# A change to a kernel

A Trainium2 kernel in raw Bass. Each change is traced through the code before it is run; then its result is given, and at the end why.

## The inputs

The reference program's inputs, by name, type and shape:

~~~text
L0_attn_hidden_states: float32 [2, 512, 256]
L0_attn_Wq: float32 [256, 256]
L0_attn_Wk: float32 [256, 64]
L0_attn_Wv: float32 [256, 64]
L0_attn_Wo: float32 [256, 256]
L0_ffn_w_gate_up: float32 [2048, 256]
L0_ffn_w_down: float32 [256, 1024]
L1_attn_W_in: float32 [768, 256]
L1_attn_b_in: float32 [768]
L1_attn_W_out: float32 [256, 256]
L1_attn_b_out: float32 [256]
L1_ffn_router_w: float32 [256, 8]
L1_ffn_gate_w: float32 [8, 256, 512]
L1_ffn_up_w: float32 [8, 256, 512]
L1_ffn_down_w: float32 [8, 512, 256]
~~~

## The kernel

This version passes the check below. Parts that the changes do not touch are left out, as marked.

~~~python
from contextlib import ExitStack
import numpy as np
import concourse.bass as bass
from concourse import mybir
ALU = mybir.AluOpType
ACT = mybir.ActivationFunctionType
F32 = mybir.dt.float32
BF16 = mybir.dt.bfloat16
F32R = mybir.dt.float32r
I32 = mybir.dt.int32
AX = mybir.AxisListType.X
P = 128
B, S, D = 2, 512, 256
TOK = B * S
NT = TOK // P
TB = S // P
KD = D // P
# ... lines 18 to 20 left out
INTER = 1024
NI = INTER // P
E, EI = 8, 512
KE = EI // P
EW = 2 * KD * EI + KE * D
MT = TOK // P + E - 1
SLOTS = MT * P
SPLIT = 3
WARM_UP = 18
ROWS_WARM, TILE_WARM = 4, 8
NSTACK = 6
KS = NSTACK * HD
KM = KS + SPLIT
RW = D + 4
TOKEN_COL, PROB_COL = D, D + 1
XR = TOK // P
# ... lines 37 to 42 stand in the diff
UNITS = B * KVH
STEPS = UNITS * TB
ROT = D // 2
def const_columns():
    widths = [("ident", P), ("before", P), ("ones", P), ("cos0", TB * 8), ("sin0e", TB * 4), ("sin0o", TB * 4),
              ("cos1", TB * ROT), ("sin1e", TB * ROT // 2), ("sin1o", TB * ROT // 2),
              ("desc", E), ("full", NT), ("lower", E * E), ("tile_id", MT), ("token", NT)]
    at, out = 0, {}
    for name, w in widths:
        out[name] = (at, w)
        at += w
    return out, at
def constants():
    cols, width = const_columns()
    c = np.zeros((P, width), np.float32)
    def put(name, a):
        lo, w = cols[name]
        c[:, lo:lo + w] = np.asarray(a, np.float32).reshape(-1, w) if np.asarray(a).size != w else np.ravel(a)
    def angles(dim):
        inv = (np.float32(1.0) / np.float32(10000.0) ** (np.arange(0, dim, 2, dtype=np.float32) / np.float32(dim)))
        pos = np.arange(S, dtype=np.float32)
        f = (pos[:, None] * inv[None, :]).astype(np.float32)
        return f.reshape(TB, P, dim // 2).transpose(1, 0, 2)
    p = np.arange(P)
    put("ident", np.eye(P))
    put("before", (p[:, None] < p[None, :]).astype(np.float32))
    put("ones", np.ones((P, P)))
    a = angles(HD // 2)
    put("cos0", np.repeat(np.cos(a), 2, axis=-1).reshape(P, -1))
    put("sin0e", -np.sin(a).reshape(P, -1))
    put("sin0o", np.sin(a).reshape(P, -1))
    a = angles(ROT)
    put("cos1", np.repeat(np.cos(a), 2, axis=-1).reshape(P, -1))
    put("sin1e", -np.sin(a).reshape(P, -1))
    put("sin1o", np.sin(a).reshape(P, -1))
    e = np.arange(E)
    put("desc", E - e)
# ... lines 80 to 86 stand in the diff
    r.view(np.int32)[:, TOKEN_COL] = TOK
    return r
SCORES_OF = ((0, 4), (4, 9), (9, 13), (13, 16))
STACK_ORDER = (8, 0, 1, 9, 2, 3, 4, 5, 6, 7)
SLACK, AHEAD = 2, 16
class Clock:
    PE = {"prob": .22, "score": .22, "values": .9, "stack_T": .45, "gate": .65, "up": .65, "down": .43, "heads_norm": .43, "max_rows": .22,
          "attn_T": .43, "wo": 1.7, "wo_half": 1.7, "rows_T": .43, "logits": 3.4}
    AFTER = .07
    ROWS_MOVED = 3.7
    def __init__(self):
        self.now = {"pe": 0., "act": 0., "dve": 0.}
        self.done = {}
    def needs(self, item):
        kind = item[0]
# ... lines 102 to 109 left out
        if kind in ("gate", "up", "down"):
            bank = {"gate": "bank6", "up": "bank7"}.get(kind, "bank" + str(6 + item[1] % 2))
# ... lines 112 to 116 left out
        if kind in ("stack_T", "attn_T", "wo", "rows_T", "logits"):
            return [("misc",)]
        return []
    def start(self, item):
        return max([self.now["pe"]] + [self.done.get(k, 0.) for k in self.needs(item)])
    def other(self, engine, time, what, since=0.):
        self.now[engine] = max(self.now[engine], since + self.AFTER) + time
        self.done[what] = self.now[engine] + self.AFTER
    def run(self, item):
        kind = item[0]
        if kind in self.PE:
# ... lines 128 to 147 left out
        elif kind in ("heads_norm", "wo"):
            self.other("dve", {"heads_norm": .8, "wo": 1.3}[kind], ("misc",), t)
        elif kind in ("stack_T", "attn_T", "rows_T", "logits"):
            self.other("act", {"stack_T": .9, "logits": .1}.get(kind, .48), ("misc",), t)
# ... lines 152 to 155 left out
        elif kind in ("slots", "norm_sums", "norm_root"):
            self.other("dve", {"slots": .55, "norm_sums": 1.2, "norm_root": .7}[kind], (kind,))
def attention_plan():
    fill = []
    for b in range(B):
# ... lines 161 to 165 left out
    total = sum(cost[f[0]] for f in fill)
    spent = 0
    after = {}
# ... lines 169 to 173 left out
    for n, (to, of) in enumerate(((3, 0), (4, 0), (5, 1))):
# ... lines 175 to 185 left out
    last = B - 1
# ... lines 187 to 222 left out
    def put(item, pace):
        while fill and (spent < pace - SLACK or spent < pace + AHEAD and clock.start(item) > clock.now["pe"] + 0.1
                        and clock.start(fill[0]) < clock.start(item) - 0.1):
            clock.run(fill[0])
            emit()
        clock.run(item)
        plan.append(item)
    for n in range(STEPS):
# ... lines 231 to 235 left out
        for hh in range(GR):
            pace = start + (total - start) * (GR * n + hh + 1) / (GR * STEPS)
# ... lines 238 to 246 left out
                items.append(("max_parts", u + 1))
            for item in items + after.pop((n, hh), []):
                put(item, pace)
    while fill:
        emit()
    plan += [("values", STEPS - 1)] + end
    assert not after
    return plan
def side_work(i):
    return {0: [("norm", 1)], 1: [("sum", 1)], 2: [("branch", 2)], 3: [("branch", 3)]}.get(i, [])
def two_gated_blocks(nc, x_in, wqkv_in, wo_in, wgu_in, wdn_in, win_in, bin_in, wout_in, bout_in,
                     router_in, experts_in, const_in, empty_in, out):
    cols, cwidth = const_columns()
# ... lines 260 to 266 stand in the diff
        def sem(name):
            return ctx.enter_context(nc.semaphore(name))
        def two_views(name, shape, parts):
            with nc.sbuf_tensor(name, shape, F32) as whole:
                pass
            assert sum(words for words, _ in parts) == int(np.prod(shape[1:]))
            return [whole] + [sb(f"{name}_{n}", [P, words], dt) for n, (words, dt) in enumerate(parts)]
        x = sb("x", [P, NT, D])
        xn, x_high0, w_high_rest = two_views("xn", [P, NT, RW], [(TB * RW, F32R), (TB * RW, F32R)])
        xnT, x_low_words = two_views("xnT", [P, KD, TOK], [(KD * TOK, F32R)])
        gx = sb("gx", [P, NT, D])
        Wm, _, x_high1, _ = two_views("experts", [P, E * EW], [(QK_AT, F32), (KD * S, F32R), (E * EW - QK_AT - KD * S, F32)])
        Sa, _, w_low_words, _ = two_views("shared", [P, 10240], [(WGU_AT, F32), (2 * KD * INTER, F32R), (10240 - WGU_AT - 2 * KD * INTER, F32)])
        late, w_high_words = two_views("late_weights", [P, 3 * INTER], [(3 * INTER, F32R)])
        wl0 = sb("wl0", [P, 1280])
        win = late[:, 0:6 * D].rearrange("p (k n) -> p k n", k=KD)
        wout = late[:, 6 * D:8 * D].rearrange("p (k n) -> p k n", k=KD)
        bin_b = late[:, 8 * D:11 * D]
        bout_b = late[:, 11 * D:12 * D]
# ... lines 286 to 291 left out
        xsT = sb("xsT", [P, 2, D])
# ... lines 293 to 296 left out
        smi = sb("smi", [P, NT], I32)
        tile_e = sb("tile_e", [P, MT], I32)
        tiles_n = sb("tiles_n", [P, 1], I32)
# ... lines 300 to 304 left out
        def slot_row(i, lo=0, hi=RW):
            a = i % XR
            if a < 3:
                return xs[:, a, lo:hi]
            return late[:, (a - 3) * RW + lo:(a - 3) * RW + hi]
# ... lines 310 to 324 left out
        qs = in_experts(8192).bitcast(BF16).rearrange("p (b h s) -> p b h s", b=B, h=HEADS)
        ks = in_experts(2048).bitcast(BF16).rearrange("p (b h s) -> p b h s", b=B, h=KVH)
        hT = in_experts(NI * S).rearrange("p (i s) -> p i s", i=NI)
        assert at[0] == QK_AT
        qk = in_experts(NT * QKH * HD).rearrange("p (j n) -> p j n", j=NT)
        vaug = in_experts(NT * KVH * VW).rearrange("p (j g c) -> p j g c", j=NT, g=KVH)
        an = in_experts(TB * D).rearrange("p (t n) -> p t n", t=TB)
        anT = in_experts(KD * S).rearrange("p (k s) -> p k s", k=KD)
        oTs = xs[:].rearrange("p a n -> p (a n)")[:, 0:S]
        mrow = in_experts(512).bitcast(BF16).rearrange("p (a s) -> p a s", a=2)
        late_expert = at[0] // EW
        stack_words = in_experts(TB * QKH * KS // 2)
        stack = stack_words.bitcast(BF16).rearrange("p (n c) -> p n c", c=KS)
        probs = Sa[:, 0:4096].rearrange("p (a h s) -> p a h s", a=2, h=GR)
        wgu = Sa[:, WGU_AT:WGU_AT + 2 * KD * INTER].rearrange("p (k n) -> p k n", k=KD)
        wdn = Sa[:, 8192:10240].rearrange("p (i n) -> p i n", i=NI)
        rot_a = gx[:, 0:5, :].rearrange("p a b -> p (a b)")
# ... lines 342 to 349 stand in the diff
        ytanh = bin_b[:, 2 * D:3 * D]
        squares = wl0[:, 1024:1280]
        hm = wl0[:, 0:1024].rearrange("p (a n) -> p a n", a=2)
        def w_high(k, lo, hi):
            if (k, lo // INTER) == (KD - 1, 1):
                return w_high_rest[:, lo - INTER:hi - INTER]
            return w_high_words[:, 2 * INTER * k + lo:2 * INTER * k + hi]
        def w_low(k, lo, hi):
            return w_low_words[:, 2 * INTER * k + lo:2 * INTER * k + hi]
        def x_high(b, k):
            return (x_high1 if b else x_high0)[:, S * k:S * k + S]
        def x_low(b, k):
            return x_low_words[:, TOK * k + S * b:TOK * k + S * b + S]
        weight_pieces = [(k, INTER * half) for half in range(2) for k in range(KD)]
        ps = ctx.enter_context(nc.psum_tensor("ps", [P, 8, 512], F32))
        misc = ps[:, 5, :]
        miscb = misc.bitcast(BF16)
        x_in_s = [sem(f"x_loaded{b}") for b in range(B)]
        names = ("acol_psum acol_ready act_step attn_T_ready bias_added branch_free branch_psum branch_ready "
                 "const_loaded cos1 counts down_ready down_tanh dve_step e_down e_gate e_gated e_h e_tanh e_up "
# ... lines 370 to 388 stand in the diff
            return u // KVH, u % KVH, r // TB, r % TB
        bank_use = {}
        uses = {2: 0, 3: 0, 6: 0, 7: 0}
        misc_use = {}
        end_bank = {("attn_T", B - 1, 1): 2, ("wo", B - 1, 0): 0, ("wo", B - 1, 1): 1, ("rows_T", B - 1, 0): 0, ("rows_T", B - 1, 1): 1,
                    ("logits", B - 1): 2}
        end_use = {it: n for n, it in enumerate(end_bank)}
        for it in plan:
            if it in end_bank:
                continue
            if it[0] in ("gate", "up") and it[2] == 0:
                b_ = (2 if it[1] == 2 else 6) + int(it[0] == "up")
            elif it[0] == "down" and it[2] == 0:
# ... lines 402 to 431 left out
        def tiles_from(eng, n_tiles, i, tile, drain):
            if i == MT:
                drain(i)
                return
            with eng.If(n_tiles > i):
                tile(i)
                tiles_from(eng, n_tiles, i + 1, tile, drain)
            with eng.Else():
                drain(i)
        def place_in_stack(a, h0=0, h1=QKH):
            return stack.rearrange("p (j h) c -> p j h c", j=TB)[:, :, h0:h1, HD * a:HD * a + HD]
        def prepare(b, stage, eng, ops, chain):
# ... lines 444 to 455 left out
            if stage == 0:
                eng.wait_ge(s["qk_copied"], 2 * (b + 1))
# ... lines 458 to 460 left out
                ops.tensor_tensor(ta, rot, angle("cos0", 8, [P, TB, QKH, 8]), ALU.mult)
                ops.tensor_tensor(tbp[:, :, :, :, 0], pair[:, :, :, :, 1], angle("sin0e", 4, shape4), ALU.mult)
                chain(ops.tensor_tensor(tbp[:, :, :, :, 1], pair[:, :, :, :, 0], angle("sin0o", 4, shape4), ALU.mult))
                chain(ops.tensor_tensor(rot, ta, tb, ALU.add))
# ... lines 465 to 479 left out
        def inverse_root(j0, j1, stage, ops, chain):
            v, y, t = st1[:, 0, j0:j1], st1[:, 4, j0:j1], st1[:, 1, j0:j1]
            if stage == 0:
                chain(ops.tensor_scalar(y.bitcast(I32), v.bitcast(I32), -0.5, float(0x5F3759DF), ALU.mult, ALU.add))
            else:
                chain(ops.tensor_tensor(t, y, y, ALU.mult))
                if ops is nc.gpsimd:
                    chain(ops.tensor_tensor(t, t, v, ALU.mult))
                    chain(ops.tensor_scalar(t, t, -0.5, 1.5, ALU.mult, ALU.add))
                    chain(ops.tensor_tensor(y, y, t, ALU.mult))
                else:
                    chain(ops.scalar_tensor_tensor(t, t, -0.5, v, ALU.mult, ALU.mult))
                    chain(ops.scalar_tensor_tensor(y, t, 1.5, y, ALU.add, ALU.mult))
# ... lines 493 to 498 left out
        def _(sp):
            sp.dma_start(x[:, 0:TB, :], x_in[:, 0:TB, :]).then_inc(x_in_s[0], 16)
            sp.dma_start(cst[:, 0:early_c], const_in[:, 0:early_c]).then_inc(s["const_loaded"], 16)
            sp.dma_start(wqkv, wqkv_in).then_inc(s["wqkv_loaded"], 16)
            sp.dma_start(x[:, TB:NT, :], x_in[:, TB:NT, :]).then_inc(x_in_s[1], 16)
            sp.dma_start(wgu, wgu_in).then_inc(s["wgu_loaded"], 16)
            sp.dma_start(wdn, wdn_in).then_inc(s["wdn_loaded"], 16)
            sp.dma_start(wo, wo_in).then_inc(s["wo_loaded"], 16)
            sp.dma_start(cst[:, early_c:cwidth], const_in[:, early_c:cwidth]).then_inc(s["late_loaded"], 16)
            sp.dma_start(router[:], router_in).then_inc(s["late_loaded"], 16)
            sp.dma_start(xs_dram.rearrange("(i p) d -> p i d", p=P),
                         empty_in.rearrange("p (o d) -> p o d", o=1).to_broadcast([P, MT, RW])).then_inc(s["slots_emptied"], 16)
            for u in range(UNITS):
                b, g = divmod(u, KVH)
                sp.wait_ge(s["misc_free"], misc_use[("max_rows", u)] + 1)
                for part in range(SPLIT):
                    sp.dma_start(qs[KS + part:KS + part + 1, b, GR * g:GR * g + GR, :],
                                 mrow[GR * part:GR * part + GR, u % 2, :]).then_inc(row_sem[u % 2], 16)
            sp.wait_ge(s["up_ready"], B * NI)
            for dst, src in ((win, win_in), (wout, wout_in), (bin_b, bin_in.partition_broadcast(P)), (bout_b, bout_in.partition_broadcast(P))):
                sp.dma_start(dst, src).then_inc(s["layer1_loaded"], 16)
            def expert_here(e):
                sp.wait_ge(exp_loaded[e], 16)
                sp.sem_inc(s["experts_here"], 1)
            def load_rows(i):
                sp.dma_start(slot_row(i), xs_dram[P * i:P * i + P, :]).then_inc(x_sem[i % XR], 16)
            sp.wait_ge(s["wo_ready"], B * TB // 2)
            for e in range(E):
                if e == late_expert:
                    sp.wait_ge(s["qT_psum"], KD)
                    sp.wait_ge(s["ksum_sq"], 1)
# ... lines 530 to 535 stand in the diff
                        load_rows(i)
                    for a in range(FIRST_EXPERTS):
# ... lines 538 to 561 stand in the diff
            pool.wait_ge(s["vone"], 1)
            nc.gpsimd.memset(vaug[:, :, :, HD:HD + 1], 1.0).then_inc(s["vone"], 1)
            pool.wait_ge(s["vone"], 2)
            nc.gpsimd.memset(ks[KS:P, :, :, :], 1.0).then_inc(s["vone"], 1)
            pool.wait_ge(s["vone"], 3)
            def lower_weights(piece):
                k, lo = weight_pieces[piece]
                pool.wait_ge(s["w_high_ready"], piece + 1)
                w = wgu[:, k, lo:lo + INTER]
                nc.gpsimd.tensor_tensor(w_low(k, lo, lo + INTER), w, w_high(k, lo, lo + INTER).bitcast(F32), ALU.subtract).then_inc(s["w_low_ready"], 1)
            def lower_rows(b):
                for k in range(KD):
                    pool.wait_ge(s["x_high_ready"], KD * b + k + 1)
                    pool.wait_ge(s["qkv_psum"], TB * (b + 1))
                    xk = xnT[:, k, S * b:S * b + S]
                    nc.gpsimd.tensor_tensor(x_low(b, k), xk, x_high(b, k).bitcast(F32), ALU.subtract).then_inc(s["x_low_ready"], 1)
# ... lines 578 to 590 left out
            def key_times_value(b):
                pool.wait_ge(s["rope_q"], b + 1)
                nc.gpsimd.tensor_tensor(kv[:, TB * b:TB * b + TB, :], qkv1[b][:, :, D:2 * D], qkv1[b][:, :, 2 * D:3 * D], ALU.mult
                                        ).then_inc(s["kv_ready"], 1)
            pool.wait_ge(s["qkv1_copied"], 1)
            pool.wait_ge(s["layer1_loaded"], 64)
            nc.gpsimd.tensor_tensor(qkv1[0][:, 1, :], qkv1[0][:, 1, :], bin_b, ALU.add).then_inc(s["bias_added"], 1)
            pool.wait_ge(s["bias_added"], 1)
            key_times_value(0)
            key_norms(0, pool, nc.gpsimd, chain)
            pool.sem_inc(s["norm_ready"], 1)
            pool.wait_ge(s["slots"], 1)
            pool.wait_ge(s["slots_emptied"], 16)
            pool.wait_ge(s["rows_norm"], 2 * NT)
            for j in range(NT):
                nc.gpsimd.indirect_dma_start(
# ... lines 607 to 630 stand in the diff
            def chain(ins):
                steps[0] += 1
                ins.then_inc(s["act_step"], 1)
                act.wait_ge(s["act_step"], steps[0])
            def apply_norm(b):
                act.wait_ge(s["std_ready"], B + b + 1)
                act.wait_ge(s["up_ready"], NI)
                for j in range(TB * b, TB * b + TB):
                    nc.scalar.activation(xn[:, j, 0:D], x[:, j, :], ACT.Identity, scale=st1[:, 4, j:j + 1], bias=st1[:, 5, j:j + 1]
                                         ).then_inc(s["rows_norm"], 1)
            for k in range(KD):
                act.wait_ge(s["xnT_psum"], k + 1)
                nc.scalar.activation(xnT[:, k, 0:S], ps[:, k, :], ACT.Copy).then_inc(s["xnT_ready"], 1)
            def projections(b):
                lo = 4 - 4 * b
                act.wait_ge(s["qkv_psum"], TB * (b + 1))
                for c in range(2):
                    nc.scalar.activation(qk[:, TB * b + 2 * c:TB * b + 2 * c + 2, :], ps[:, lo + 2 * c:lo + 2 * c + 2, 0:QKH * HD],
                                         ACT.Copy).then_inc(s["qk_copied"], 1)
# ... lines 650 to 655 left out
            def round_rows(b, k):
                act.wait_ge(s["xnT_ready"], KD * (b + 1))
                nc.scalar.activation(x_high(b, k), xnT[:, k, S * b:S * b + S], ACT.Copy).then_inc(s["x_high_ready"], 1)
# ... lines 659 to 665 left out
            act.wait_ge(s["xnT_psum"], B * KD)
# ... lines 667 to 671 left out
            def key_squares(b):
                for j in range(TB * b, TB * b + TB):
                    act.wait_ge(s["rope_q"], b + 1)
                    chain(nc.scalar.activation(squares, qkv1[b][:, j % TB, D:2 * D], ACT.Square, accum_out=st1[:, 2, j:j + 1]))
                nc.scalar.activation(st1[:, 3, TB * b:TB * b + TB], st1[:, 2, TB * b:TB * b + TB], ACT.Copy).then_inc(s["ksum_sq"], 1)
            for it in plan:
                kind = it[0]
                if kind == "qkv1" and it[1:] == (1, 2):
                    act.wait_ge(s["qkv1_psum"], 2)
                    act.wait_ge(s["stack_T"], 10 * B)
                    nc.scalar.activation(qkv1[0][:, 1, :], qkv1_bank(1).rearrange("p a n -> p (a n)")[:, 0:3 * D], ACT.Copy
                                         ).then_inc(s["qkv1_copied"], 1)
# ... lines 684 to 686 left out
                elif kind == "prob":
                    _, n, hh = it
                    act.wait_ge(s["prob_ready"], 4 * n + hh + 1)
# ... lines 690 to 701 left out
                elif kind == "norm_apply" and it[1] < B - 1:
# ... lines 703 to 720 left out
                elif kind == "down" and it[2] == NI - 1:
# ... lines 722 to 727 left out
                    nc.scalar.activation(gated[:, j % 2, 0:D], ps[:, 6 + j % 2, 0:D], ACT.Tanh, scale=0.25).then_inc(s["down_tanh"], 1)
# ... lines 729 to 741 left out
            def q_copy(n):
                b, k = divmod(n, KD)
                act.wait_ge(s["qT_psum"], n + 1)
                nc.scalar.activation(xnT[:, k, S * b:S * b + S], ps[:, q_bank[n], :], ACT.Copy).then_inc(s["qT_ready"], 1)
            def xsT_copy(i):
                act.wait_ge(s["xs_T"], i + 1)
                if i >= 2:
                    act.wait_ge(s["e_up"], i - 1)
                nc.scalar.activation(xsT[:, i % 2, :], ps[:, 4, 0:D], ACT.Copy).then_inc(s["xsT_ready"], 1)
# ... lines 751 to 755 left out
            def result_tanh(k):
                act.wait_ge(s["y_half"], k + 1)
                if k:
                    act.wait_ge(s["y_ready"], k)
                nc.scalar.activation(ytanh, ysb[:, k % 2, :], ACT.Tanh).then_inc(s["y_tanh"], 1)
            def tile(i):
# ... lines 762 to 767 left out
                if i + 1 < MT:
# ... lines 769 to 775 left out
            for n in range(B * KD):
# ... lines 777 to 779 left out
            for i in range(SURE):
                tile(i)
            n_tiles = act.value_load(tiles_n[0:1, 0:1], min_val=SURE, max_val=MT)
            tiles_from(act, n_tiles, SURE, tile, rest)
        @block.vector
        def _(dve):
# ... lines 786 to 797 left out
            def norm_root(b, stage):
# ... lines 799 to 802 left out
                if stage == 3:
                    nc.vector.scalar_tensor_tensor(st1[:, 5, j0:j1], mv[:, j0:j1, 0], -1.0, st1[:, 4, j0:j1], ALU.mult, ALU.mult
                                                   ).then_inc(s["std_ready"], 1)
            def apply_norm(layer, b):
                dve.wait_ge(s["std_ready"], B * layer + b + 1)
                for j in range(TB * b, TB * b + TB):
                    nc.vector.tensor_scalar(xn[:, j, 0:D], x[:, j, :], st1[:, 4, j:j + 1], st1[:, 5, j:j + 1], ALU.mult, ALU.add
                                            ).then_inc(s["rows_norm"], 1)
            for b in range(B):
# ... lines 812 to 818 left out
            for k in range(KD):
                dve.wait_ge(s["xnT_psum"], KD + k + 1)
                nc.vector.tensor_copy(xnT[:, k, S:2 * S], ps[:, KD + k, :]).then_inc(s["xnT_ready"], 1)
            def qkv1_bias(j):
                dve.wait_ge(s["qkv1_psum"], j + 1)
                if j == 0:
                    dve.wait_ge(s["stack_T"], 10 * B)
                nc.vector.tensor_tensor(qkv1[j // TB][:, j % TB, :], qkv1_bank(j).rearrange("p a n -> p (a n)")[:, 0:3 * D], bin_b, ALU.add
                                        ).then_inc(s["qkv1_ready"], 1)
            def rope1(b):
                r2 = qkv1[b][:, :, 0:2 * D].rearrange("p j (q n) -> p j q n", q=2)
# ... lines 830 to 839 left out
                dve.wait_ge(s["qkv1_ready"], biased(TB * b + TB - 1))
                dve.wait_ge(s["bias_added"], 1)
                nc.vector.tensor_tensor(ta, rot, angle("cos1", [P, TB, 2, ROT]), ALU.mult)
                nc.vector.tensor_tensor(tbp[:, :, :, :, 0], pair[:, :, :, :, 1], angle("sin1e", half), ALU.mult)
                chain(nc.vector.tensor_tensor(tbp[:, :, :, :, 1], pair[:, :, :, :, 0], angle("sin1o", half), ALU.mult))
                nc.vector.tensor_tensor(rot, ta, tb, ALU.add).then_inc(s["rope_q"], 1)
# ... lines 846 to 848 left out
            for it in plan:
# ... lines 850 to 864 left out
                elif kind == "slots":
                    to, of = it[1:]
                    dve.wait_ge(s["parts_in"], B)
                    nc.vector.tensor_copy(place_in_stack(to, 0, HEADS), place_in_stack(of, 0, HEADS)).then_inc(s["slots_copied"], 1)
                elif kind == "norm_sums":
                    _, b, c = it
                    dve.wait_ge(s["x1_part"], TB // 2 * b + c + 1)
# ... lines 872 to 874 left out
                elif kind == "norm_apply" and it[1] == B - 1:
# ... lines 876 to 887 left out
                elif kind == "gated":
# ... lines 889 to 894 left out
                    nc.vector.scalar_tensor_tensor(gated[:, c % 2, :], tanh_g[:, c % 2, :], 1.0, ps[:, bk, :], ALU.add, ALU.mult
                                                   ).then_inc(free_sem[bk], 1)
                elif kind == "hidden":
# ... lines 898 to 905 left out
                    nc.vector.tensor_tensor(hT[:, i, :], gated[:, c % 2, :], ps[:, bk, :], ALU.mult).then_inc(free_sem[bk], 1)
                    dve.wait_ge(free_sem[bk], n + 1)
                elif kind == "down" and it[2] == NI - 1:
                    j = it[1]
                    dve.wait_ge(s["down_tanh"], j + 1)
                    if j == 0:
                        dve.wait_ge(s["parts_done"], B)
                    bk, n = bank_use[("down", j)]
                    nc.vector.scalar_tensor_tensor(gx[:, j, :], gated[:, j % 2, 0:D], 1.0, ps[:, bk, 0:D], ALU.add, ALU.mult
# ... lines 915 to 921 left out
                elif kind == "heads_norm":
# ... lines 923 to 930 left out
                    nc.vector.tensor_tensor(an[:, :, 64 * g:64 * g + 64].rearrange("p t (h c) -> p t h c", h=GR),
                                            o4[:, :, :, 0:HD], r.to_broadcast([P, TB, GR, HD]), ALU.mult).then_inc(s["misc_free"], 1)
                elif kind == "wo":
# ... lines 934 to 940 left out
                    t = gx[:, j:j + 2, :].rearrange("p j n -> p (j n)")
                    xx = x[:, j:j + 2, :].rearrange("p j n -> p (j n)")
                    bank, read, value = place(it)
                    nc.vector.tensor_tensor(t, t, bank, ALU.mult).then_inc(read, 1)
                    dve.wait_ge(read, value)
                    nc.vector.scalar_tensor_tensor(xx, t, 0.25, xx, ALU.mult, ALU.add).then_inc(s["x1_part"], 1)
# ... lines 947 to 950 left out
                elif kind == "routing_start":
                    dve.wait_ge(s["late_loaded"], 32)
                    nc.vector.tensor_copy(xn[:, :, TOKEN_COL:TOKEN_COL + 1].bitcast(I32), const("token").rearrange("p (j o) -> p j o", o=1))
# ... lines 954 to 962 left out
            dve.wait_ge(*place(("logits", B - 1))[1:])
# ... lines 964 to 968 left out
            chain(nc.vector.tensor_tensor(l3, l3, desc, ALU.mult))
            chain(nc.vector.tensor_reduce(t83, l3, AX, ALU.max))
            chain(nc.vector.tensor_tensor(oh3, desc, t83.to_broadcast([P, NT, E]), ALU.is_equal))
            for level in range(2):
                chain(nc.vector.tensor_tensor(before_tile(level + 1), before_tile(level), before_tile(level, 1 << level), ALU.add))
            nc.vector.tensor_tensor(before_tile(3), before_tile(2), before_tile(2, 4), ALU.add).then_inc(s["onehot"], 1)
# ... lines 975 to 985 left out
            chain(nc.vector.tensor_reduce(tiles.rearrange("p (e o) -> p e o", o=1), big, AX, ALU.add))
            chain(nc.vector.tensor_tensor(big, const("lower").rearrange("p (e k) -> p e k", e=E),
                                          tiles.rearrange("p (o k) -> p o k", o=1).to_broadcast([P, E, E]), ALU.mult))
            chain(nc.vector.tensor_reduce(base.rearrange("p (e o) -> p e o", o=1), big, AX, ALU.add))
            nc.vector.tensor_tensor(end, base, tiles, ALU.add)
            chain(nc.vector.tensor_scalar_mul(base, base, float(P)))
            c3 = cnt[:, 0:64].rearrange("p (j e) -> p j e", j=NT)
            chain(nc.vector.tensor_tensor(l3, c3, base.rearrange("p (o e) -> p o e", o=1).to_broadcast([P, NT, E]), ALU.add))
            chain(nc.vector.tensor_tensor(l3, l3, oh3, ALU.mult))
            t8b = rsum[:, 0:NT]
            chain(nc.vector.tensor_reduce(t8b.rearrange("p (j o) -> p j o", o=1), l3, AX, ALU.add))
            nc.vector.tensor_copy(smi[:], t8b).then_inc(s["slots"], 1)
            te = tanh_g[:, 0, 0:MT * E].rearrange("p (i e) -> p i e", i=MT)
            tr = tanh_g[:, 0, 256:256 + MT]
            chain(nc.vector.tensor_tensor(te, const("tile_id").rearrange("p (i o) -> p i o", o=1).to_broadcast([P, MT, E]),
                                          end.rearrange("p (o e) -> p o e", o=1).to_broadcast([P, MT, E]), ALU.is_ge))
            chain(nc.vector.tensor_reduce(tr.rearrange("p (i o) -> p i o", o=1), te, AX, ALU.add))
            nc.vector.tensor_scalar_min(tile_e[:], tr, float(E - 1))
            nc.vector.tensor_copy(tiles_n[:], end[:, E - 1:E]).then_inc(s["tile_experts"], 1)
            def sum_tiles(b):
# ... lines 1006 to 1008 left out
                for j in range(j0 + 1, j0 + TB):
                    ins = nc.vector.scalar_tensor_tensor(kv[:, j0, :], kv[:, j, :], st1[:, 4, j:j + 1], kv[:, j0, :], ALU.mult, ALU.add)
# ... lines 1011 to 1013 left out
            def scaled_output(b):
# ... lines 1015 to 1017 left out
                for k in range(KD):
                    nc.vector.tensor_scalar_mul(wsc[:, b, k, :], wout[:, k, :], acol[:, KD * b + k:KD * b + k + 1]).then_inc(s["wsc_ready"], 1)
            def branch(c):
                two = lambda a: a[:, 2 * c:2 * c + 2, 0:D]
                bank = ps[:, branch_bank[c], :].rearrange("p (j n) -> p j n", j=2)
                dve.wait_ge(s["branch_psum"], c + 1)
                nc.vector.tensor_tensor(two(gx), bank, bout_b.rearrange("p (o n) -> p o n", o=1).to_broadcast([P, 2, D]), ALU.add
                                        ).then_inc(s["branch_free"], 1)
                dve.wait_ge(s["branch_free"], c + 1)
                nc.vector.tensor_tensor(two(gx), two(gx), two(xn), ALU.add).then_inc(s["branch_ready"], 1)
            qkv1_bias(TB + 1)
            qkv1_bias(TB + 2)
            dve.wait_ge(s["norm_ready"], 1)
            sum_tiles(0)
            qkv1_bias(TB + 3)
            scaled_output(0)
            rope1(1)
            branch(0)
# ... lines 1036 to 1046 stand in the diff
                    dve.wait_ge(s["hm_T"], i - 1)
                nc.vector.scalar_tensor_tensor(gated[:, i % 2, :], tanh_g[:, i % 2, :], 1.0, ps[:, i % 2, :], ALU.add, ALU.mult
                                               ).then_inc(s["e_gated"], 1)
# ... lines 1050 to 1057 stand in the diff
                    if kind == "norm":
                        key_norms(n, dve, nc.vector, chain)
                        sum_tiles(n)
                    elif kind == "sum":
                        scaled_output(n)
# ... lines 1063 to 1084 stand in the diff
                for _ in range(n):
                    nc.tensor.transpose(ps[:, bank, 0:P], ident, ident)
            pe.wait_ge(s["const_loaded"], 16)
            keep_warm(WARM_UP, 7)
            for b in range(B):
                for t in range(TB):
                    pe.wait_ge(s["rows_norm"], TB * b + t + 1)
                    for k in range(KD):
                        last = nc.tensor.transpose(ps[:, KD * b + k, P * t:P * t + P], xn[:, TB * b + t, P * k:P * k + P], ident)
                        if t == TB - 1:
                            last.then_inc(s["xnT_psum"], 1)
                if b == 0:
                    pe.wait_ge(s["wqkv_loaded"], 16)
                for k in range(KD):
                    pe.wait_ge(s["xnT_ready"], k + 1 if b == 0 else B * KD)
# ... lines 1100 to 1105 left out
            pe.wait_ge(s["qk_copied"], 2)
# ... lines 1107 to 1109 left out
            def misc_bank(it):
                if misc_use.get(it):
                    pe.wait_ge(s["misc_free"], misc_use[it])
            def wo_product(b, c, a, k, bank):
                at_ = P * (2 * c + a)
                return nc.tensor.matmul(bank[:, D * a:D * a + D], anT[:, k, at_:at_ + P], wo[:, k, :],
                                        start=k == 0 and a == 0, stop=k == KD - 1 and a == 1)
            def qkv(j, part):
# ... lines 1118 to 1127 left out
                elif j == 3:
                    pe.wait_ge(s["qkv1_copied"], 1)
                else:
                    pe.wait_ge(s["qkv1_ready"], biased(j - 2))
# ... lines 1132 to 1134 left out
                if part == 2:
                    last.then_inc(s["qkv1_psum"], 1)
            for it in plan:
                kind = it[0]
                if kind == "stack_T":
# ... lines 1140 to 1148 left out
                    elif n == 2:
                        pe.wait_ge(s["qk_copied"], 2 * B)
                        pe.wait_ge(s["v_copied"], B)
# ... lines 1152 to 1202 left out
                elif kind == "prob":
# ... lines 1204 to 1213 left out
                    nc.tensor.matmul(ps[:, 2 + hh % 2, :], ks[0:KM, b, g, P * t:P * t + P], qs[0:KM, b, GR * g + hh, :],
                                     start=True, stop=True).then_inc(s["prob_ready"], 1)
# ... lines 1216 to 1233 left out
                elif kind == "attn_T":
                    _, b, k = it
                    bank = place(it)[0]
                    g = (KVH // KD) * (k + 1) - 1 if b == B - 1 else KVH - 1
# ... lines 1238 to 1249 left out
                elif kind == "wo":
# ... lines 1251 to 1254 left out
                    for a in range(2):
                        for k in range(1 if b == B - 1 else 0, KD):
# ... lines 1257 to 1260 left out
                elif kind in ("gate", "up"):
# ... lines 1262 to 1271 left out
                    if i == 0:
                        pe.wait_ge(s["x_low_ready"], KD * b + k + 1)
# ... lines 1274 to 1280 left out
                elif kind == "down":
# ... lines 1282 to 1290 left out
                    ins = nc.tensor.matmul(ps[:, bk, 0:D], hT[:, i, P * (j % TB):P * (j % TB) + P], wdn[:, i, :],
# ... lines 1292 to 1300 left out
            nc.tensor.matmul(ps[:, 5, 0:NT * E + E], const("before"), onehot, start=True, stop=False)
            nc.tensor.matmul(ps[:, 5, 0:NT * E + E], const("ones"), before_tile(3), start=False, stop=True).then_inc(s["counts"], 1)
            whole_qkv(TB + 2)
            def rows_T(i):
                pe.wait_ge(x_sem[i % XR], 16 * (i // XR + 1))
                if i:
                    pe.wait_ge(s["xsT_ready"], i)
                for k in range(KD):
                    last = nc.tensor.transpose(ps[:, 4, P * k:P * k + P], slot_row(i, P * k, P * k + P), ident)
                last.then_inc(s["xs_T"], 1)
# ... lines 1311 to 1317 left out
            def down(i):
                pe.wait_ge(s["hmT_ready"], i + 1)
                if i:
                    pe.wait_ge(s["y_half"], i)
                else:
                    pe.wait_ge(s["branch_free"], 2)
                for k in range(KE):
                    last = nc.tensor.matmul(ps[:, 6, 0:D], hmT[:, i % 2, P * k:P * k + P],
                                            Wm[:, bass.ds(base[i] + 2 * KD * EI + D * k, D)], start=k == 0, stop=k == KE - 1)
                last.then_inc(s["e_down"], 1)
            base = {}
            def tile(i):
# ... lines 1330 to 1332 left out
                pe.wait_ge(s["xsT_ready"], i + 1)
                if i >= 2:
                    pe.wait_ge(s["e_gated"], i - 1)
                for k in range(KD):
                    last = nc.tensor.matmul(ps[:, i % 2, :], xsT[:, i % 2, P * k:P * k + P], Wm[:, bass.ds(base[i] + EI * k, EI)],
# ... lines 1338 to 1343 left out
                for k in range(KD):
                    last = nc.tensor.matmul(ps[:, 2 + i % 2, :], xsT[:, i % 2, P * k:P * k + P], Wm[:, bass.ds(base[i] + EI * (KD + k), EI)],
                                            start=k == 0, stop=k == KD - 1)
                last.then_inc(s["e_up"], 1)
                if i + 1 < MT:
# ... lines 1349 to 1351 left out
            def q_T(n):
                b, k = divmod(n, KD)
                pe.wait_ge(s["rope_q"], b + 1)
                if n == B * KD - 1:
# ... lines 1356 to 1358 left out
                last.then_inc(s["qT_psum"], 1)
# ... lines 1360 to 1367 left out
            def branch(c):
                pe.wait_ge(s["wsc_ready"], KD * (2 * c // TB + 1))
                pe.wait_ge(s["qT_ready"], KD * (2 * c // TB + 1))
                if c >= 2:
                    pe.wait_ge(s["branch_free"], c)
                for a in range(2):
                    j = 2 * c + a
                    for k in range(KD):
                        last = nc.tensor.matmul(ps[:, branch_bank[c], D * a:D * a + D], xnT[:, k, P * j:P * j + P], wsc[:, j // TB, k, :],
# ... lines 1377 to 1382 left out
            pe.wait_ge(s["qkv1_ready"], biased(NT - 2))
# ... lines 1384 to 1387 left out
            pe.wait_ge(s["qkv1_ready"], biased(NT - 1))
            pe.wait_ge(s["qT_ready"], B * KD)
# ... lines 1390 to 1394 left out
            for i in range(SURE):
# ... lines 1396 to 1401 left out
            n_tiles = pe.value_load(tiles_n[0:1, 0:1], min_val=SURE, max_val=MT)
# ... lines 1403 to 1405 left out
            tiles_from(pe, n_tiles, SURE, tile, rest)
def kernel(**inputs):
    import concourse.bacc as bacc
    from concourse.bass_utils import run_bass_kernel_spmd
    def deep(w):
        w = np.asarray(w)
        return np.ascontiguousarray(w.reshape(w.shape[0] // P, P, w.shape[1]).transpose(1, 0, 2))
    a = {k: np.asarray(v) for k, v in inputs.items()}
    g, u, d = a["L1_ffn_gate_w"], a["L1_ffn_up_w"], a["L1_ffn_down_w"]
    experts = np.stack([np.concatenate([deep(w[e]).reshape(P, -1) for w in (g, u, d)], axis=1) for e in range(E)])
    arrays = {
        "x": deep(a["L0_attn_hidden_states"].reshape(TOK, D)),
        "wqkv": deep(np.concatenate([a["L0_attn_Wq"], a["L0_attn_Wk"], a["L0_attn_Wv"]], axis=1)),
# ... lines 1419 to 1431 left out
    args = [nc.dram_tensor(f"in_{n}", v.shape, mybir.dt.from_np(v.dtype), kind="ExternalInput").ap() for n, v in arrays.items()]
    out = nc.dram_tensor("out_x", (P, NT, D), F32, kind="ExternalOutput").ap()
# ... lines 1434 to 1436 left out
    return np.ascontiguousarray(y.transpose(1, 0, 2)).reshape(B, S, D)
~~~

## The check

Each version is built for the chip and then run in the instruction-level simulator with its race detector on. The run must end, and the outputs must be finite and agree with the reference within bounds. A version can fail by a data race, a semaphore race, a deadlock, NaN or inf, wrong values, a read of memory that it has not written, or a refusal by the build. The simulator fills memory that was never written with NaN and refuses most reads of bytes that still belong to an earlier tile.

## Change 1, to the kernel above

~~~diff
--- before.py
+++ after.py
@@ -37,6 +37,8 @@
 FIRST_EXPERTS = 3
 SURE = TOK // P
 VW = 32
+HELD = SURE - 1
+GATHERED = 4
 QK_AT = 8192 + 2048 + NI * S
 WGU_AT = 4096
 LN_EPS = 1e-5
@@ -80,7 +82,7 @@
     put("full", np.arange(NT) * P)
     put("lower", (e[None, :] < e[:, None]).astype(np.float32).ravel())
     put("tile_id", np.arange(MT))
-    put("token", p[:, None] + P * np.arange(NT)[None, :])
+    put("token", p[:, None] * NT + np.arange(NT)[None, :])
     return c
 def empty_row():
     r = np.zeros((P, RW), np.float32)
@@ -260,7 +262,9 @@
     plan = attention_plan()
     early_c = cols["cos1"][0]
     xs_dram = nc.dram_tensor("slot_rows", (SLOTS, RW), F32, kind="Internal").ap()
-    y_dram = nc.dram_tensor("expert_results", (TOK, D), F32, kind="Internal").ap()
+    xg_dram = nc.dram_tensor("token_rows", (TOK, 2 * D), F32, kind="Internal").ap()
+    xg_rows = xg_dram.rearrange("(p j) d -> p j d", p=P)
+    out_rows = out.rearrange("p j d -> (p j) d")
     with ExitStack() as ctx:
         def sb(name, shape, dt=F32):
             return ctx.enter_context(nc.sbuf_tensor(name, shape, dt))
@@ -342,8 +346,8 @@
         qkv1 = (stack_words[:, 0:TB * 3 * D].rearrange("p (j n) -> p j n", j=TB), Sa[:, 0:TB * 3 * D].rearrange("p (j n) -> p j n", j=TB))
         kv = Sa[:, 6144:8192].rearrange("p (j n) -> p j n", j=NT)
         rope_t = Sa[:, 4096:6144]
-        yg = Sa[:, 0:2048].rearrange("p (j n) -> p j n", j=NT)
-        ya = Sa[:, 4096:6144].rearrange("p (j n) -> p j n", j=NT)
+        held = Sa[:, 0:D * HELD].rearrange("p (j n) -> p j n", j=HELD)
+        gathered = x[:].rearrange("p (a c) n -> p a (c n)", a=GATHERED)
         hmT = Sa[:, 8192:9216].rearrange("p (a n) -> p a n", a=2)
         wsc = Sa[:, 3072:4096].rearrange("p (b k n) -> p b k n", b=B, k=KD)
         ysb = bin_b[:, 0:2 * D].rearrange("p (a n) -> p a n", a=2)
@@ -370,19 +374,18 @@
                  "early_gate_free early_up_free end_free exp_done experts_here first_part gate_free gate_ready heads_T "
                  "heads_copied hmT_ready hm_T identb_ready ksum_sq kv_ready kv_summed late_loaded layer1_loaded logits "
                  "max_done misc_free mparts_ready mrow_psum norm_ready onehot out_ready parts_done parts_in pool_step "
-                 "prob_ready product_done product_ready qT_psum qT_ready qk_copied qkv1_copied qkv1_psum qkv1_ready "
+                 "prob_ready product_ready qT_psum qT_ready qk_copied qkv1_copied qkv1_psum qkv1_ready "
                  "qkv_psum results_stored rope_q rows_T rows_norm scattered score_ready slots slots_copied "
                  "slots_emptied stack_T stack_copied stack_copied2 std_ready tanh_done tile_experts up_free up_ready "
                  "v_copied values_done vone w_high_ready w_low_ready wdn_loaded wgu_loaded wo_loaded wo_ready "
-                 "wqkv_loaded wsc_ready x1_part x_high_ready x_low_ready xnT_psum xnT_ready xsT_ready xs_T y_half "
+                 "wqkv_loaded wsc_ready x1_part x_stored g_stored x_high_ready x_low_ready xnT_psum xnT_ready xsT_ready xs_T y_half "
                  "y_ready y_tanh").split()
         s = {n: sem(n) for n in names}
         row_sem = [sem(f"max_rows_moved{a}") for a in range(2)]
-        y_store = [sem(f"y_stored{a}") for a in range(2)]
+        out_store = [sem(f"out_stored{a}") for a in range(GATHERED)]
+        gather_sem = [sem(f"token_rows_here{a}") for a in range(GATHERED)]
         exp_loaded = [sem(f"expert{e}_in") for e in range(E)]
         x_sem = [sem(f"slot_rows_loaded{a}") for a in range(XR)]
-        result_sem = [sem(f"results_loaded{q}") for q in range(NT // 2)]
-        out_sem = [sem(f"out_stored{q}") for q in range(NT // 2)]
         block = ctx.enter_context(nc.Block())
         def score_at(m):
             u, r = divmod(m, 16)
@@ -530,6 +533,8 @@
                     sp.wait_ge(s["kv_ready"], 1)
                 sp.dma_start(Wm[:, e * EW:(e + 1) * EW], experts_in[e]).then_inc(exp_loaded[e], 16)
                 if e == FIRST_EXPERTS - 1:
+                    sp.wait_ge(s["x1_part"], B * TB // 2)
+                    sp.dma_start(xg_rows[:, :, 0:D], x[:]).then_inc(s["x_stored"], 16)
                     sp.wait_ge(s["scattered"], 16 * NT)
                     sp.wait_ge(s["qkv1_psum"], NT)
                     for i in range(XR):
@@ -538,24 +543,22 @@
                         expert_here(a)
             for e in range(FIRST_EXPERTS, E):
                 expert_here(e)
+            sp.wait_ge(s["branch_ready"], NT // 2)
+            sp.dma_start(xg_rows[:, :, D:2 * D], gx[:]).then_inc(s["g_stored"], 16)
             def reload_rows(i):
                 if i + XR < MT:
                     sp.wait_ge(s["xs_T"], i + 1)
-                    sp.wait_ge(y_store[i % 2], 16 * (i // 2 + 1))
+                    sp.wait_ge(out_store[i % GATHERED], 16 * (i // GATHERED + 1))
                     load_rows(i + XR)
             for i in range(SURE):
                 reload_rows(i)
             sp.wait_ge(s["tile_experts"], 1)
             n_tiles = sp.value_load(tiles_n[0:1, 0:1], min_val=SURE, max_val=MT)
-            tiles_from(sp, n_tiles, SURE, reload_rows, lambda i: None)
+            def all_loaded(n):
+                for i in range(n, min(n + XR, MT)):
+                    sp.wait_ge(x_sem[i % XR], 16 * (i // XR + 1))
+            tiles_from(sp, n_tiles, SURE, reload_rows, all_loaded)
             sp.wait_ge(s["results_stored"], 1)
-            for q in range(NT // 2):
-                sp.dma_start(yg[:, 2 * q:2 * q + 2, :], y_dram.rearrange("(j p) d -> p j d", p=P)[:, 2 * q:2 * q + 2, :]).then_inc(result_sem[q], 16)
-            for q in range(NT // 2):
-                sp.wait_ge(s["out_ready"], q + 1)
-                sp.dma_start(out[:, 2 * q:2 * q + 2, :], x[:, 2 * q:2 * q + 2, :]).then_inc(out_sem[q], 16)
-            for q in range(NT // 2):
-                sp.wait_ge(out_sem[q], 16)
         @block.gpsimd
         def _(pool):
             nc.gpsimd.memset(vaug[:, :, :, HD:VW], 0.0).then_inc(s["vone"], 1)
@@ -607,24 +610,37 @@
                     out=xs_dram[:, :], out_offset=bass.IndirectOffsetOnAxis(ap=smi[:, j:j + 1], axis=0),
                     in_=xn[:, j, :], in_offset=None).then_inc(s["scattered"], 16)
             key_times_value(1)
+            def by_token(i):
+                return bass.IndirectOffsetOnAxis(ap=slot_row(i, TOKEN_COL, TOKEN_COL + 1).bitcast(I32), axis=0)
+            def gather(i):
+                if i >= GATHERED:
+                    pool.wait_ge(out_store[i % GATHERED], 16 * (i // GATHERED))
+                pool.wait_ge(x_sem[i % XR], 16 * (i // XR + 1))
+                nc.gpsimd.indirect_dma_start(
+                    out=gathered[:, i % GATHERED, :], out_offset=None, in_=xg_dram[:, :], in_offset=by_token(i),
+                    bounds_check=TOK - 1, oob_is_err=False).then_inc(gather_sem[i % GATHERED], 16)
             def store(i):
-                pool.wait_ge(s["y_ready"], i + 1)
+                pool.wait_ge(s["out_ready"], i + 1)
                 nc.gpsimd.indirect_dma_start(
-                    out=y_dram[:, :], out_offset=bass.IndirectOffsetOnAxis(ap=slot_row(i, TOKEN_COL, TOKEN_COL + 1).bitcast(I32), axis=0),
-                    in_=ysb[:, i % 2, :], in_offset=None, bounds_check=TOK - 1, oob_is_err=False).then_inc(y_store[i % 2], 16)
+                    out=out_rows[:, :], out_offset=by_token(i),
+                    in_=gathered[:, i % GATHERED, 0:D], in_offset=None, bounds_check=TOK - 1, oob_is_err=False
+                ).then_inc(out_store[i % GATHERED], 16)
+                if i + GATHERED - 1 < MT:
+                    gather(i + GATHERED - 1)
             def all_stored(n):
-                for a in range(2):
-                    pool.wait_ge(y_store[a], 16 * ((n + 1 - a) // 2))
+                for i in range(n, min(n + GATHERED - 1, MT)):
+                    pool.wait_ge(gather_sem[i % GATHERED], 16 * (i // GATHERED + 1))
+                for a in range(GATHERED):
+                    pool.wait_ge(out_store[a], 16 * ((n + GATHERED - 1 - a) // GATHERED))
                 pool.sem_inc(s["results_stored"], 1)
+            pool.wait_ge(s["x_stored"], 16)
+            pool.wait_ge(s["g_stored"], 16)
+            for i in range(GATHERED - 1):
+                gather(i)
             for i in range(SURE):
                 store(i)
             n_tiles = pool.value_load(tiles_n[0:1, 0:1], min_val=SURE, max_val=MT)
             tiles_from(pool, n_tiles, SURE, store, all_stored)
-            for q in range(NT // 2 - 1, NT // 2):
-                pool.wait_ge(result_sem[q], 16)
-                pool.wait_ge(s["branch_ready"], NT // 2)
-                nc.gpsimd.tensor_tensor(ya[:, 2 * q:2 * q + 2, :], yg[:, 2 * q:2 * q + 2, :], gx[:, 2 * q:2 * q + 2, :], ALU.mult
-                                        ).then_inc(s["product_ready"], 1)
         @block.scalar
         def _(act):
             steps = [0]
@@ -1036,11 +1052,28 @@
             branch(1)
             def result(k):
                 dve.wait_ge(s["e_down"], k + 1)
-                if k >= 2:
-                    dve.wait_ge(y_store[k % 2], 16 * (k // 2))
                 nc.vector.tensor_scalar_mul(ysb[:, k % 2, :], ps[:, 6, 0:D], slot_row(k, PROB_COL, PROB_COL + 1)).then_inc(s["y_half"], 1)
+                if k < HELD:
+                    dve.wait_ge(s["y_tanh"], k + 1)
+                    nc.vector.scalar_tensor_tensor(held[:, k, :], ytanh, 1.0, ysb[:, k % 2, :], ALU.add, ALU.mult).then_inc(s["y_ready"], 1)
+                    return
+                row = gathered[:, k % GATHERED, :]
+                dve.wait_ge(s["y_half"], k + 1)
+                dve.wait_ge(gather_sem[k % GATHERED], 16 * (k // GATHERED + 1))
+                nc.vector.tensor_tensor(row[:, D:2 * D], ysb[:, k % 2, :], row[:, D:2 * D], ALU.mult).then_inc(s["product_ready"], 1)
+                dve.wait_ge(s["product_ready"], k + 1)
                 dve.wait_ge(s["y_tanh"], k + 1)
-                nc.vector.scalar_tensor_tensor(ysb[:, k % 2, :], ytanh, 1.0, ysb[:, k % 2, :], ALU.add, ALU.mult).then_inc(s["y_ready"], 1)
+                nc.vector.scalar_tensor_tensor(row[:, D:2 * D], ytanh, 1.0, row[:, D:2 * D], ALU.add, ALU.mult).then_inc(s["y_ready"], 1)
+                dve.wait_ge(s["y_ready"], k + 1)
+                nc.vector.tensor_tensor(row[:, 0:D], row[:, D:2 * D], row[:, 0:D], ALU.add).then_inc(s["out_ready"], 1)
+            def final(k):
+                row = gathered[:, k % GATHERED, :]
+                dve.wait_ge(s["y_ready"], k + 1)
+                dve.wait_ge(gather_sem[k % GATHERED], 16 * (k // GATHERED + 1))
+                nc.vector.tensor_tensor(row[:, D:2 * D], held[:, k, :], row[:, D:2 * D], ALU.mult).then_inc(s["product_ready"], 1)
+                dve.wait_ge(s["product_ready"], k + 1)
+                nc.vector.tensor_tensor(row[:, 0:D], row[:, D:2 * D], row[:, 0:D], ALU.add).then_inc(s["out_ready"], 1)
+            finals = {SURE - 3: (0, 1), SURE - 2: (2, 3), SURE - 1: (4, 5), SURE: (6,)}
             def tile(i):
                 dve.wait_ge(s["e_tanh"], i + 1)
                 if i >= 2:
@@ -1050,8 +1083,16 @@
                 dve.wait_ge(s["e_gated"], i + 1)
                 dve.wait_ge(s["e_up"], i + 1)
                 nc.vector.tensor_tensor(hm[:, i % 2, :], gated[:, i % 2, :], ps[:, 2 + i % 2, :], ALU.mult).then_inc(s["e_h"], 1)
+                last_rows(i)
+            def last_rows(i):
+                if i >= SURE:
+                    for k in finals.get(i, ()):
+                        final(k)
                 if i:
                     result(i - 1)
+                if i < SURE:
+                    for k in finals.get(i, ()):
+                        final(k)
             for i in range(SURE):
                 tile(i)
                 for kind, n in side_work(i):
@@ -1063,22 +1104,7 @@
                     elif kind == "branch":
                         branch(n)
             n_tiles = dve.value_load(tiles_n[0:1, 0:1], min_val=SURE, max_val=MT)
-            tiles_from(dve, n_tiles, SURE, tile, lambda i: result(i - 1))
-            def total(q):
-                if q == NT // 2 - 1:
-                    dve.wait_ge(s["product_ready"], 1)
-                else:
-                    dve.wait_ge(s["product_done"], q + 1)
-                nc.vector.tensor_tensor(x[:, 2 * q:2 * q + 2, :], ya[:, 2 * q:2 * q + 2, :], x[:, 2 * q:2 * q + 2, :], ALU.add
-                                        ).then_inc(s["out_ready"], 1)
-            for q in range(NT // 2):
-                if q < NT // 2 - 1:
-                    dve.wait_ge(result_sem[q], 16)
-                    nc.vector.tensor_tensor(ya[:, 2 * q:2 * q + 2, :], yg[:, 2 * q:2 * q + 2, :], gx[:, 2 * q:2 * q + 2, :], ALU.mult
-                                            ).then_inc(s["product_done"], 1)
-                if q:
-                    total(q - 1)
-            total(NT // 2 - 1)
+            tiles_from(dve, n_tiles, SURE, tile, last_rows)
         @block.tensor
         def _(pe):
             def keep_warm(n, bank):
~~~

### Trace

**Step 1. The hunks.**
- Constants: `HELD = SURE - 1` = 7, since `SURE` = 1024/128 = 8; `GATHERED = 4`.
- `token` becomes p·NT + j, from p + 128j.
- `y_dram` goes; `xg_dram` (1024 × 512), `xg_rows` and `out_rows` come.
- `yg`, `ya` go; `held` = `Sa` words 0..1791; `gathered` = `x` as four blocks of 512 words.
- Semaphores: `product_done`, `y_store`, `result_sem`, `out_sem` go; `x_stored`, `g_stored`, `out_store[4]`, `gather_sem[4]` come.
- SP: stores `x` and `gx` to `xg_dram`, gates reloads on `out_store`, drains loads, loses the final output DMAs.
- Pool: `gather`, a new `store` to `out_rows`, a new drain; the last product goes.
- Vector: `result` holds or finishes, `final`, `last_rows`; `total` goes.

**Step 2. Row numbering and shapes.** `xg_rows` is `"(p j) d -> p j d"` with p = 128, so token (p, j) lies at row 8p + j. `out_rows` flattens (P, NT, D) to the same row. The constant is `p[:, None] * NT + np.arange(NT)`: p = 127, j = 7 gives 1023. One gathered row is 512 words, and a block of `gathered` is 2 × 256 = 512. Columns 0:D carry `x`, D:2D carry `gx`. Output is written from `gathered[..., 0:D]`, 256 words. The three numberings agree.

**Step 3. Does overwriting `x` hit a live reader?** The first gather stands behind `pool.wait_ge(s["x_stored"], 16)`, so the DRAM copy has finished reading. That copy waits `x1_part` ≥ 4, the number of `wo` updates (`norm_sums` waits 2b + c + 1, top value 4). Layer 1 normalization reads `x` on Scalar and Vector; Pool waited `rows_norm` ≥ `2 * NT` before scattering, and the gathers follow on that queue. The old late reader `total` is removed. No printed reader remains.

**Step 4. Is `gx` complete and stable when stored?** SP waits `branch_ready` ≥ 4. Each `branch(c)` increments it on its final add, and `branch(3)` is the last, after tile 3. The gather additionally waits `g_stored`. The two stores write disjoint columns, and no gather starts before both have completed.

**Step 5. `held` over `qkv1[1]`.** `qkv1[1]` is `Sa` words 0..3071, so `held[0]`, first written in tile 1 by `result(0)`, lands on layer 1 data for batch 1. Who may still read it?
- Vector's `rope1(1)` ran before the tile loop.
- PE's query transposes: PE waits `qT_ready` ≥ `B * KD` before its tile loop, and `result(0)` waits `e_down` ≥ 1. The PSUM page of the Trainium skill states that matmuls start and complete in program order.
- Pool's `key_times_value(1)` and Scalar's `key_squares(1)` feed the batch 1 norms and sums. `side_work(0)` gives `("norm", 1)`, which runs `key_norms` and `sum_tiles` on Vector before tile 1. The waits inside are left out; those calls consume `kv` and the square sums, but the exact waits cannot be quoted.

`wsc` starts at 3072, `rope_t` at 4096, `kv` at 6144 and `hmT` at 8192; 1792 reaches none. Nothing printed shows an open reader.

**Step 6. Vector order by hand.** i = 1: `result(0)` fills `held[0]`, `y_ready` = 1. i = 5: `result(4)`, then finals 0 and 1. i = 6: `result(5)`, finals 2, 3. i = 7: `result(6)`, finals 4, 5. At i = 8, as a tile or as the drain, the `i >= SURE` branch runs final 6 before `result(7)`. Thus `product_ready` and `out_ready` rise as 1..7 for rows 0..6, and row 7 makes both 8, matching `product_ready, k + 1`. For i = 15 the drain runs `result(14)`. No row is repeated or missing for n = 8 through 15.

**Step 7. Read-after-write and buffer reuse.** In `final`, the product waits `y_ready` and the gather, and the add waits `product_ready`. In the late `result`, each dependent operation has its wait: `y_half`, `product_ready`, `y_ready`. The held branch has no direct `y_half` wait, but it waits `y_tanh`, and `result_tanh` waits `y_half` ≥ k + 1 first. Is `ysb` now unprotected without `y_store`? Pool no longer reads it. Scalar's read for k−2 is covered by that row's `y_tanh` wait, and Vector's own reads for k−2 by `e_down` ≥ k + 1, since PE's `down(k)` waits `y_half` ≥ k, which Vector raises after them. `ytanh` is guarded by `y_ready` ≥ k.

**Step 8. Gathers and slot reuse.** Pool issues gathers 0, 1, 2; `store(0)` then issues 3; `store(1)` issues 4 after `out_store[0]` ≥ 16. Gather 7 follows `store(4)` and waits `out_store[3]` ≥ 16. Gather 14 follows `store(11)` and waits `out_store[2]` ≥ 48, that is, stores 2, 6, 10. Each store waits Vector, and Vector waited the gather, so each semaphore has one DMA in flight. The DMA page's warning about two DMAs filling one count is met.

**Step 9. Can the queues wait in a circle?** Final 0 at i = 5 needs gather 0, which needs `g_stored`, which needs branch 3 at i = 3. SP reaches that wait after all expert announcements, so PE is not starved. Reload 0 needs store 0 and brings row 8 for tile 8: final 0 is already past. Reload 6 needs store 6, hence final 6 at i = 8, and brings row 14, first needed far later. `store(7)` needs `result(7)`, which the drain also supplies when n = 8. Gather 10 needs row 10, loaded by reload 2. No cycle appears.

**Step 10. Index bytes and drains.** `load_rows(i + XR)` overwrites token and probability of row i only after `xs_T` and `out_store[i % GATHERED]` at 16(i//4 + 1). The latter follows PROB's read, gather i and store i. With n = 9, `all_stored` waits gathers 9..11 and store counts 3, 2, 2, 2: tiles {0,4,8}, {1,5}, {2,6}, {3,7}. SP's `all_loaded` covers rows n..14, all issued by reloads 0..6. Pool reads `tiles_n` after `out_ready`, which follows its writer on Vector.

**Step 11. Padding rows.** Their token is 1024, above `TOK - 1`, and `oob_is_err=False` skips them. A skipped gather leaves old `x`, which was written and is finite; row and probability are zero, so the product is zero and the store skips the row too. Gathers beyond n see only emptied rows from `xs_dram`. That a fully skipped gather still posts its 16 is not stated by the Trainium skill; nothing printed says otherwise. Every real token has one slot, so every `out` row is written.

**Step 12. Forecast.** No fault emerges from the printed lines. The riskiest new access is `held[0]` over `qkv1[1]`; its PE reader is closed by `dve.wait_ge(s["e_down"], k + 1)`, with the Pool and Scalar readers resting on partly unseen waits in the tile 0 side work. Reuse of `x` is closed by `x_stored` and `rows_norm`. The version is expected to pass.

Verdict before the run: it passes the check (chance of passing: 84 in 100).

### Result

The version passed the check. It also gave the right result on a Trainium2 chip.

## Why change 1 passed

A near version failed with a semaphore race:

~~~text
SemaphoreRace: The program ends on core 0 but no engine of the core is ordered after these semaphore increments. Wait for each on core 0 before the program ends (a plain Pool drain also waits for Pool's own DMAs):
  semaphore $224 slot_rows_loaded6: SP (I-161) (incremented it to 32)
~~~

From that version to this one:

~~~diff
--- before.py
+++ after.py
@@ -555,5 +555,8 @@
             sp.wait_ge(s["tile_experts"], 1)
             n_tiles = sp.value_load(tiles_n[0:1, 0:1], min_val=SURE, max_val=MT)
-            tiles_from(sp, n_tiles, SURE, reload_rows, lambda i: None)
+            def all_loaded(n):
+                for i in range(n, min(n + XR, MT)):
+                    sp.wait_ge(x_sem[i % XR], 16 * (i // XR + 1))
+            tiles_from(sp, n_tiles, SURE, reload_rows, all_loaded)
             sp.wait_ge(s["results_stored"], 1)
         @block.gpsimd
~~~

The easiest place to break is the end of the program. `reload_rows` loads all rows up to 14 whatever the tile count, because SP runs reloads 0 to 6 unconditionally and `MT` is 15. Row i increments `x_sem[i % 8]`; row 14 takes `slot_rows_loaded6` from 16 to 32, the value in the message.

In the near version the printed waits on row loads stop a little past the rows that are used. After `store(i)`, Pool runs `gather(i + 3)`, which waits `x_sem`; with n tiles the last gather is n + 2, or 14 if that is less. Naming only semaphore 6 fits n = 11, likely: gathers end at 13, and row 14 has no waiter. PE's part is partly left out.

In this version `all_loaded` waits on SP for rows n to 14, so every such increment is ordered before the end. The near version had `lambda i: None`. The rule comes from the message: some engine must be ordered after each DMA's increment before the program ends.

That lambda also stood in the kernel before the change. What protected it there is not fully printed; likely SP's later DMAs with their `out_sem` waits, which this change removes. The DMA page of the Trainium skill says completion is not FIFO per issuing engine, so a wait on a later DMA does not in general cover an earlier one.

The trace in hindsight. Step 10 decided it: "SP's `all_loaded` covers rows n..14" is exactly the line the near version lacked, though step 12 ranked `held[0]` as the riskiest place.

Step 11 is false in "A skipped gather leaves old `x`": from gather 4 on, the block holds an earlier tile's finished row. It is finite all the same, so the conclusion stands.

Step 5 rested partly on left-out waits in the norm and sum code, and step 11 on a guess that skipped gathers post 16. The pass settles both for the run made; the chip's right result agrees.

To carry over. When a change removes the final output DMAs and their waits from a queue, list every DMA issued ahead unconditionally and check that some engine still waits for its last increment at each possible trip count.
